# Starting the first score units during the projection phase on one PSUM bank pair, and moving the normalised-token copy from GpSimd to VectorE

A Trainium2 kernel in raw Bass, reviewed for correctness before it was run.

## The reference

~~~python
import numpy as np
import jax
import jax.numpy as jnp
def _softmax(x, axis=-1):
    return jax.nn.softmax(x, axis=axis)
def _gelu(x):
    return jax.nn.gelu(x, approximate=True)
def _silu(x):
    return jax.nn.silu(x)
def _sigmoid(x):
    return jax.nn.sigmoid(x)
def _layernorm(x, axis=-1, eps=1e-05):
    m = jnp.mean(x, axis=axis, keepdims=True)
    v = jnp.var(x, axis=axis, keepdims=True)
    return (x - m) / jnp.sqrt(v + eps)
def _scatter_add(tgt, idx, src, axis=0):
    return tgt.at[idx].add(src)
def _segment_sum(src, seg, n):
    return jax.ops.segment_sum(src, seg, n)
kernel_name = 'mk_audio_tower_d1_tok_audfeat512_r4_00b314'
def setup_inputs(seed: int=0):
    np.random.seed(seed)
    _w = jnp.asarray
    def _rec_inputs():
        import jax
        import jax.numpy as jnp
        _rk = jax.random.key(seed)
        x = -0.000125008 + 0.999885 * jax.random.normal(jax.random.fold_in(_rk, 1), (4, 750, 64), jnp.float32)
        return x
    x = _rec_inputs()
    def _L0_tok_setup():
        import jax, jax.numpy as jnp
        import numpy as np
        CONTEXT = 5
        STRIDE = 1
        DILATION = 1
        PADDING = 0
        key = jax.random.key(seed)
        k1, k2, k3 = jax.random.split(key, 3)
        B, T, D, O = (32, 1024, 64, 128)
        x = jax.random.normal(k1, (B, T, D), dtype=jnp.float32)
        W = jax.random.normal(k2, (O, CONTEXT * D), dtype=jnp.float32) * 0.02
        b = jax.random.normal(k3, (O,), dtype=jnp.float32) * 0.02
        return {'x': x, 'W': W, 'b': b}
    _L0_tok_all = _L0_tok_setup()
    _L0_tok_in = {k: v for k, v in _L0_tok_all.items() if k in ('W', 'b')}
    del _L0_tok_all
    def _L0_attn_setup():
        import jax, jax.numpy as jnp
        import numpy as np
        from math import sqrt
        key = jax.random.key(seed)
        k1, k2, k3, k4 = jax.random.split(key, 4)
        bs, N, D, H = (2, 1024, 128, 8)
        z = jax.random.normal(k1, (bs, N, D), dtype=jnp.float32)
        w_qkv = jax.random.normal(k2, (3 * D, D), dtype=jnp.float32) * (1.0 / sqrt(D))
        w_agg = jax.random.normal(k3, (D, D), dtype=jnp.float32) * (1.0 / sqrt(D))
        b_agg = jax.random.normal(k4, (D,), dtype=jnp.float32) * 0.01
        return {'z': z, 'w_qkv': w_qkv, 'w_agg': w_agg, 'b_agg': b_agg}
    _L0_attn_all = _L0_attn_setup()
    _L0_attn_in = {k: v for k, v in _L0_attn_all.items() if k in ('w_qkv', 'w_agg', 'b_agg')}
    del _L0_attn_all
    def _L0_ffn_setup():
        import jax, jax.numpy as jnp
        import numpy as np
        B, N, D, E = (8, 2048, 128, 8)
        H = 2 * D
        key = jax.random.key(seed)
        ks = jax.random.split(key, 7)
        s = 0.02
        return {'x': jax.random.normal(ks[0], (B, N, D), dtype=jnp.float32), 'W1': jax.random.normal(ks[1], (E, D, H), dtype=jnp.float32) * s, 'b1': jnp.zeros((E, H), dtype=jnp.float32), 'W2': jax.random.normal(ks[2], (E, H, D), dtype=jnp.float32) * s, 'b2': jnp.zeros((E, D), dtype=jnp.float32), 'Wg': jax.random.normal(ks[3], (D, E), dtype=jnp.float32) * s, 'bg': jnp.zeros((E,), dtype=jnp.float32)}
    _L0_ffn_all = _L0_ffn_setup()
    _L0_ffn_in = {k: v for k, v in _L0_ffn_all.items() if k in ('W1', 'b1', 'W2', 'b2', 'Wg', 'bg')}
    del _L0_ffn_all
    return {'x': x, 'L0_tok_W': _L0_tok_in['W'], 'L0_tok_b': _L0_tok_in['b'], 'L0_attn_w_qkv': _L0_attn_in['w_qkv'], 'L0_attn_w_agg': _L0_attn_in['w_agg'], 'L0_attn_b_agg': _L0_attn_in['b_agg'], 'L0_ffn_W1': _L0_ffn_in['W1'], 'L0_ffn_b1': _L0_ffn_in['b1'], 'L0_ffn_W2': _L0_ffn_in['W2'], 'L0_ffn_b2': _L0_ffn_in['b2'], 'L0_ffn_Wg': _L0_ffn_in['Wg'], 'L0_ffn_bg': _L0_ffn_in['bg']}
def reference(x, L0_tok_W, L0_tok_b, L0_attn_w_qkv, L0_attn_w_agg, L0_attn_b_agg, L0_ffn_W1, L0_ffn_b1, L0_ffn_W2, L0_ffn_b2, L0_ffn_Wg, L0_ffn_bg):
    import jax
    import jax.numpy as jnp
    def _L0_tok_ref(x, W, b):
        import jax, jax.numpy as jnp
        import numpy as np
        CONTEXT = 5
        STRIDE = 1
        DILATION = 1
        PADDING = 0
        B, T, D = x.shape
        O = W.shape[0]
        kernel = W.reshape(O, CONTEXT, D).transpose(1, 2, 0)
        out = jax.lax.conv_general_dilated(x, kernel, window_strides=(STRIDE,), padding=[(PADDING, PADDING)], rhs_dilation=(DILATION,), dimension_numbers=('NHC', 'HIO', 'NHC'))
        return out + b
    def _L0_attn_ref(z, w_qkv, w_agg, b_agg):
        import jax, jax.numpy as jnp
        import numpy as np
        from math import sqrt
        bs, N, D = z.shape
        H = 8
        Dh = D // H
        qkv = jnp.einsum('bnd,ed->bne', z, w_qkv).reshape(bs, N, 3, H, Dh)
        q, k, v = jnp.moveaxis(qkv, 2, 0)
        q = q.transpose(0, 2, 1, 3)
        k = k.transpose(0, 2, 1, 3)
        v = v.transpose(0, 2, 1, 3)
        scores = jnp.einsum('bhnd,bhmd->bhnm', q, k) / sqrt(Dh)
        attn = jax.nn.softmax(scores, axis=-1)
        sa = jnp.einsum('bhnm,bhmd->bhnd', attn, v)
        sa = sa.transpose(0, 2, 1, 3).reshape(bs, N, H * Dh)
        out = jnp.einsum('bnd,ed->bne', sa, w_agg) + b_agg
        return out
    def _L0_ffn_ref(x, W1, b1, W2, b2, Wg, bg):
        import jax, jax.numpy as jnp
        import numpy as np
        B, N, D, E = (8, 2048, 128, 8)
        H = 2 * D
        Bs, Ns, Ds = x.shape
        xf = x.reshape(Bs * Ns, Ds)
        logits = xf @ Wg + bg
        idx = jnp.argmax(logits, axis=-1)
        out = jnp.zeros_like(xf)
        num_experts = W1.shape[0]
        for e in range(num_experts):
            h = jax.nn.relu(xf @ W1[e] + b1[e])
            y = h @ W2[e] + b2[e]
            out = jnp.where((idx == e)[:, None], y, out)
        return out.reshape(Bs, Ns, Ds)
    h = _L0_tok_ref(x, L0_tok_W, L0_tok_b)
    h = h + _L0_attn_ref(_layernorm(h, axis=-1), L0_attn_w_qkv, L0_attn_w_agg, L0_attn_b_agg)
    h = h + _L0_ffn_ref(_layernorm(h, axis=-1), L0_ffn_W1, L0_ffn_b1, L0_ffn_W2, L0_ffn_b2, L0_ffn_Wg, L0_ffn_bg)
    return h
_drawn_inputs = setup_inputs
def setup_inputs(seed=0):
    import zlib
    import numpy as np
    out = dict(_drawn_inputs(seed))
    spreads = {'L0_ffn_b1': (0.0, 0.1), 'L0_ffn_b2': (0.0, 0.1), 'L0_ffn_bg': (0.0, 0.1)}
    factors = {}
    for name, (base, spread) in spreads.items():
        noise = np.random.default_rng([zlib.crc32(name.encode()), seed]).standard_normal(out[name].shape)
        drawn = base * np.exp(spread * noise) if base else spread * noise
        out[name] = jnp.asarray(drawn.astype(out[name].dtype))
    for name, factor in factors.items():
        out[name] = (out[name] * factor).astype(out[name].dtype)
    return out
~~~

## The kernel before

This version passed the check below.

Parts that the change does not touch are left out, as marked.

~~~python
import struct
from contextlib import ExitStack
import concourse.bass as bass
from concourse import mybir
def _program(nc, x, tok_w, tok_b, w_qkv, w_agg, b_agg, w1, b1, w2, b2, wg, bg, out):
    F32, BF16 = mybir.dt.float32, mybir.dt.bfloat16
    I32, U32 = mybir.dt.int32, mybir.dt.uint32
    ALU, ACT, AX = mybir.AluOpType, mybir.ActivationFunctionType, mybir.AxisListType
    P = 128
    B, T, D = x.shape
    O = tok_w.shape[0]
    CTX = tok_w.shape[1] // D
    L = T - CTX + 1
    H, DH = 8, O // 8
    E, _, HID = w1.shape
    NT = -(-L // P)
    LAST = L - (NT - 1) * P
    LP = NT * P
    HALF = L // 2
    G = 4
    NG = B * H // G
    GB = H // G
    NPART, NPROD = 3, 6
    KR = NPROD * DH
    TT = B * NT
    FT = ((B * L + E * (P - 1)) // P + 1) // 2 * 2
    NPAIR = FT // 2
    ROW = 2 * O + 1
    HC = HID // P
    EPS = 1e-5
    SCALE = float(DH) ** -0.5
    XLAST = T - (NT - 1) * P
    assert O == P and 2 * D == P and L == 2 * HALF and GB == 2 and NT == 6 and HC == 2
    Q_RUNS = [(0, 0, 3), (3, 0, 2), (5, 0, 1)]
    K_RUNS = [(0, 0, 1), (1, 0, 1), (2, 0, 1), (3, 1, 1), (4, 1, 1), (5, 2, 1)]
    parts_dram = nc.dram_tensor("parts_scratch", (2, B, H, NPART * DH, L), BF16).ap()
    xs_dram = nc.dram_tensor("sorted_tokens", (FT * P, ROW), F32).ap()
    ctx = ExitStack()
    with ctx:
        def sb(name, shape, dt=F32):
            return ctx.enter_context(nc.sbuf_tensor(name, shape, dt))
        def sem(name):
            return ctx.enter_context(nc.semaphore(name))
        ps = ctx.enter_context(nc.psum_tensor("ps", [P, 8 * 512], F32))
# ... lines 45 to 98 left out
        RING_F = 4
# ... lines 100 to 133 left out
        hb_done = sem("hb_done")
        max_ps, max_done, msplit, msplit_chain = sem("max_ps"), sem("max_done"), sem("msplit"), sem("msplit_chain")
        mrow_ps, mrow_done = sem("mrow_ps"), sem("mrow_done")
        mrows_a, mrows_b = sem("mrows_a"), sem("mrows_b")
# ... lines 138 to 141 left out
        z2t_ps, z2t_done, log_ps, log_done = sem("z2t_ps"), sem("z2t_done"), sem("log_ps"), sem("log_done")
        ln2_chain, var2_done, rstd2_done, z2_done = sem("ln2_chain"), sem("var2_done"), sem("rstd2_done"), sem("z2_done")
        pow_chain, pow2_chain = sem("pow_chain"), sem("pow2_chain")
        parts_free = sem("parts_free")
        zc_done, wg_loaded, experts_loaded = sem("zc_done"), sem("wg_loaded"), sem("experts_loaded")
        r_chain, r_hot_done, rank_ps, pos_done, expert_done = (
            sem("r_chain"), sem("r_hot_done"), sem("rank_ps"), sem("pos_done"), sem("expert_done"))
        scattered, fxt_ps, fxt_done = sem("scattered"), sem("fxt_ps"), sem("fxt_done")
        fx_loaded = [sem(f"fx_loaded{u}") for u in range(2)]
        fr_loaded, out_stored = ([sem(f"{n}{u}") for u in range(RING_F)] for n in ("fr_loaded", "out_stored"))
        fh_ps, fh_done, fht_ps, fht_done = sem("fh_ps"), sem("fh_done"), sem("fht_ps"), sem("fht_done")
        fy_ps, fy_done = sem("fy_ps"), sem("fy_done")
        fy_chain = sem("fy_chain")
        turns = sem("turns")
        fill_done, filled, ids_done = sem("fill_done"), sem("filled"), sem("ids_done")
        krow_done, krows_done, r_consts = sem("krow_done"), sem("krows_done"), sem("r_consts")
        EXP_FREE, PV_FREE = 3, 3
        ONE_FREE = 1
        FY_FREE = 4
        assert NPAIR % RING_F == 0 and NPAIR > 2 * RING_F
        UNITS = NT * G
        X_STEP = {1: 7, 0: 17}
        SETS = 2 * NT
        PAIRS = G * SETS
        STACK = 16 * (len(Q_RUNS) + len(K_RUNS))
        HS = NT // 2
        HSTEPS = SETS
        NCONST = 11
        def krows(t):
            return P if t < NT - 1 else LAST
        def x_bank(half, first=False):
            return bank(4 if first else 4 + (2 * X_STEP[half] + 1) % 3)
        def experts_from(engine, regs, q, n):
            engine.reg_load(regs[0:n], r_expi[0:1, bass.ds(2 * q, n)])
            e = [engine.snap(reg, min_val=0, max_val=E - 1) for reg in regs[0:n]]
            return [e[k:k + 2] for k in range(0, n, 2)]
        block = ctx.enter_context(nc.Block())
        @block.sync
        def _(sp):
            def load_x(b):
                for k, n in ((0, XLAST), (1, XLAST - 1)):
                    sp.dma_start(x_in[:, 0:NT - 1, k * D:(k + 1) * D],
                                     x[b, k:k + (NT - 1) * P, :].rearrange("(t p) d -> p t d", p=P)).then_inc(x_loaded, 16)
                    sp.dma_start(x_in[0:n, NT - 1, k * D:(k + 1) * D],
                                     x[b, k + (NT - 1) * P:T, :]).then_inc(x_loaded, 16)
            sp.sem_inc(parts_free, ONE_FREE)
            sp.sem_inc(stack_loaded, ONE_FREE)
            sp.wait_ge(x_pad, 1)
            load_x(0)
# ... lines 191 to 198 left out
            def next_x(b):
                sp.wait_ge(xt_ps, b)
                sp.sem_inc(turns, 1)
                load_x(b)
            def stack_thirds(b):
# ... lines 204 to 217 left out
                sp.sem_inc(parts_free, 1)
                sp.wait_ge(stack_loaded, STACK * b + ONE_FREE)
                sp.sem_inc(turns, 1)
                for a, dst, runs in ((0, qstack, Q_RUNS), (1, kstack, K_RUNS)):
# ... lines 222 to 233 left out
            with sp.Fori(B - 3, B) as b:
                stack_thirds(b)
            def max_rows(half, grp, n_done):
                cols, s = ((0, 3 * P), mrows_a) if half == 0 else ((3 * P, L), mrows_b)
                sp.wait_ge(mrow_done, n_done)
# ... lines 239 to 245 left out
            def load_o(b):
                sp.dma_start(o_bat[:, :, :], o_all[:, bass.ds(b * GB, GB), :]).then_inc(o_loaded, 16)
            EB = E // B
            def load_experts(i):
# ... lines 250 to 265 left out
            with sp.Fori(1, B) as b:
                sp.wait_ge(ot_ps, b)
                sp.sem_inc(turns, 1)
                sp.wait_ge(o_done, ONE_FREE + 2 * GB * (b + 1))
                sp.sem_inc(turns, 1)
                load_o(b)
# ... lines 272 to 274 left out
            def load_pair(q, u, m):
                sp.dma_start(f_x[:, u, :, :], xs_dram[bass.ds(q * 2 * P, 2 * P), 0:O].rearrange("(k p) n -> p k n", p=P)
                             ).then_inc(fx_loaded[u], 16)
            def load_residual(q, u, m, free=True):
                if free:
                    sp.wait_ge(out_stored[u], 32 * m)
# ... lines 281 to 292 left out
            AHEAD = 3
# ... lines 294 to 305 left out
        def _(pool):
            nc.gpsimd.memset(ident[:], 0.0).then_inc(consts, 1)
            pool.wait_ge(consts, 1)
            nc.gpsimd.affine_select(out=ident[:], in_=ident[:], compare_op=ALU.not_equal, fill=1.0, base=0,
                                    pattern=[[-1, P]], channel_multiplier=1).then_inc(consts, 1)
            nc.gpsimd.memset(xt[:, LP:LP + 8], 0.0).then_inc(consts, 1)
            nc.gpsimd.memset(minus_half[:], -0.5).then_inc(consts, 1)
            nc.gpsimd.memset(ones[:], 1.0).then_inc(consts, 1)
            nc.gpsimd.memset(r_zero[:], 0.0).then_inc(consts, 1)
            nc.gpsimd.memset(v_grp[:], 0.0).then_inc(consts, 1)
            nc.gpsimd.memset(negmax[:], 0.0).then_inc(consts, 1)
            pool.wait_ge(consts, 8)
            nc.gpsimd.tensor_copy(identb[:], ident[:]).then_inc(consts, 1)
            nc.gpsimd.memset(v_grp[:, :, :, DH:DH + 1], 1.0).then_inc(consts, 1)
            nc.gpsimd.memset(o_all[:, :, L:LP], 1.0).then_inc(consts, 1)
            def deviations(b, var, chain, done):
                pool.wait_ge(var, b + 1)
                nc.gpsimd.tensor_tensor(rstd[:], veps[:], minus_half[:], ALU.pow).then_inc(chain, 1)
                pool.wait_ge(chain, b + 1)
                nc.gpsimd.tensor_tensor(nmr[:], nmean[:], rstd[:], ALU.mult).then_inc(done, 1)
            def residual_bias(b):
                pool.wait_ge(w_loaded, 16 * 5)
# ... lines 328 to 334 left out
            nc.gpsimd.iota(r_e8[:], pattern=[[-1, E]], base=E, channel_multiplier=0,
                           allow_small_or_imprecise_dtypes=True).then_inc(r_consts, 1)
            nc.gpsimd.iota(r_lim[:], pattern=[[P, TT + 1]], base=0, channel_multiplier=0,
                           allow_small_or_imprecise_dtypes=True).then_inc(r_consts, 1)
            nc.gpsimd.iota(r_tile_no[:], pattern=[[1, FT]], base=0, channel_multiplier=0,
                           allow_small_or_imprecise_dtypes=True).then_inc(r_consts, 1)
            nc.gpsimd.memset(r_valid[:], 1.0).then_inc(r_consts, 1)
            pool.wait_ge(r_consts, 4)
            nc.gpsimd.affine_select(out=r_valid[:, NT - 1:TT:NT], in_=r_valid[:, NT - 1:TT:NT], compare_op=ALU.is_ge,
# ... lines 344 to 347 left out
            pool.wait_ge(xt_ps, B)
            nc.gpsimd.memset(fill[:, 0:ROW - 1], 0.0).then_inc(fill_done, 1)
            nc.gpsimd.memset(fill[:, ROW - 1:ROW].bitcast(I32), B * L).then_inc(fill_done, 1)
            def split_maxima(half, grp, idx):
                pool.wait_ge(max_done, UNITS * grp + HS * G * (half + 1))
                pool.sem_inc(turns, 1)
                src, dst = negmax[:, half, :, :], mparts[:, half, :, :]
                nc.gpsimd.tensor_copy(dst[:, :, 0:G], src).then_inc(msplit_chain, 1)
                pool.wait_ge(msplit_chain, 3 * idx + 1)
                nc.gpsimd.tensor_tensor(negr[:], src, dst[:, :, 0:G], ALU.subtract).then_inc(msplit_chain, 1)
                pool.wait_ge(msplit_chain, 3 * idx + 2)
                pool.sem_inc(turns, 1)
                nc.gpsimd.tensor_copy(dst[:, :, G:2 * G], negr[:]).then_inc(msplit_chain, 1)
                pool.wait_ge(msplit_chain, 3 * idx + 3)
                nc.gpsimd.tensor_tensor(dst[:, :, 2 * G:3 * G], negr[:], dst[:, :, G:2 * G],
                                        ALU.subtract).then_inc(msplit, 1)
            def copy_values(grp, t):
                nc.gpsimd.tensor_copy(v_grp[:, t, :, 0:DH],
                                      v_all[:, grp, t, :].rearrange("p (h d) -> p h d", h=G)).then_inc(vgrp_done, 1)
            pool.wait_ge(v_done, 1)
            for t in range(NT):
                copy_values(0, t)
            split_maxima(0, 0, 0)
            split_maxima(1, 0, 1)
            with pool.Fori(0, NG - 1) as g:
                split_maxima(0, g + 1, 2 * g + 2)
                for t in range(NT):
                    if t == NT - 2:
                        split_maxima(1, g + 1, 2 * g + 3)
                    pool.wait_ge(pv_done, SETS * g + PV_FREE + NT + t + 1)
                    pool.sem_inc(turns, 1)
                    copy_values(g + 1, t)
            pool.wait_ge(pv_done, PV_FREE + SETS * (NG - 1))
            nc.gpsimd.iota(rows[:, :, ROW - 1].bitcast(I32), pattern=[[L, B], [P, NT]], base=0,
                           channel_multiplier=1).then_inc(ids_done, 1)
            def copy_z(b):
                nc.gpsimd.tensor_copy(rows[:, bass.ds(b * NT, NT), 0:O], z[:]).then_inc(zc_done, 1)
            pool.sem_inc(zc_done, ONE_FREE)
            deviations(0, var2_done, pow2_chain, rstd2_done)
            with pool.Fori(0, B - 1) as b:
                pool.wait_ge(z2_done, b + 1)
                pool.sem_inc(turns, 1)
                deviations(b + 1, var2_done, pow2_chain, rstd2_done)
                copy_z(b)
            pool.wait_ge(z2_done, B)
            copy_z(B - 1)
            pool.wait_ge(zc_done, ONE_FREE + B)
            pool.wait_ge(ids_done, 1)
            pool.wait_ge(filled, 16 * NG)
            pool.wait_ge(pos_done, 1)
            for t in range(TT):
                n = krows(t % NT)
                pool.indirect_dma_start(out=xs_dram[:, :],
                                        out_offset=bass.IndirectOffsetOnAxis(ap=r_posi[0:n, t:t + 1], axis=0),
                                        in_=rows[0:n, t, :], in_offset=None).then_inc(scattered, 16)
            def scatter_out(q, u):
                for k in range(2):
                    pool.wait_ge(fy_done, FY_FREE + 2 * q + k + 1)
                    pool.sem_inc(turns, 1)
                    pool.indirect_dma_start(out=out.rearrange("b l n -> (b l) n"),
                                            out_offset=bass.IndirectOffsetOnAxis(
                                                ap=f_r[:, u, k, O:O + 1].bitcast(U32), axis=0),
                                            in_=f_y[:, u, k, :], in_offset=None, bounds_check=B * L - 1,
                                            oob_is_err=False).then_inc(out_stored[u], 16)
            with pool.Fori(0, NPAIR // RING_F) as j:
                for u in range(RING_F):
                    scatter_out(RING_F * j + u, u)
        @block.scalar
        def _(act):
            def copy_xt(b):
                act.wait_ge(xt_ps, b + 1)
                nc.scalar.copy(xt[:, 0:LP], ps[:, 0:LP]).then_inc(xt_done, 1)
            def normalise(b, src, ready, done):
                act.wait_ge(ready, b + 1)
# ... lines 422 to 425 left out
            def copy_zt(b):
                act.wait_ge(zt_ps, b + 1)
                nc.scalar.copy(zt[:], ps[:, 4 * 512:4 * 512 + LP]).then_inc(zt_done, 1)
            def qkv_copies(b):
                act.wait_ge(parts_free, b + 1)
# ... lines 431 to 436 left out
                nc.scalar.copy(v_all[:, bass.ds(b * GB, GB), :, :].rearrange("p g t n -> p t g n"),
                               ps[:, 4 * 512:4 * 512 + LP].rearrange("p (t g n) -> p t g n", t=NT, g=GB)
                               ).then_inc(v_done, 1)
            def second_thirds(b):
                for a in range(2):
                    act.wait_ge(rest_done, 2 * b + a + 1)
                    nc.scalar.copy(parts[:, a, 1, :], rest[:, a, :]).then_inc(mid_done, 1)
            def h_tile(t):
# ... lines 445 to 467 left out
            act.sem_inc(o_done, ONE_FREE)
            def copy_max_rows(half, idx, first=False):
                act.wait_ge(mrow_ps, idx + 1)
                nc.scalar.copy(mrows[:, half, :],
                               x_bank(half, first).bitcast(BF16)[0:NPART * G, 0:HS * P]).then_inc(mrow_done, 1)
            def exponentials(g, s, last=False):
                n = krows((s % HSTEPS) // 2)
                for a in range(2):
# ... lines 476 to 487 left out
            def copy_outputs(g, half):
                act.wait_ge(pv_done, SETS * g + PV_FREE + NT * (half + 1))
                nc.scalar.copy(o_all[:, g, half * HALF:(half + 1) * HALF], bank(7, HALF)).then_inc(o_done, 1)
            copy_max_rows(0, 0, first=True)
            act.wait_ge(parts_free, B + 1)
# ... lines 493 to 505 left out
            with act.Fori(0, B) as b:
                act.wait_ge(zc_done, ONE_FREE + b)
                normalise(b, residual_tile, rstd2_done, z2_done)
                act.wait_ge(z2t_ps, b + 1)
                nc.scalar.copy(zt[:], ps[:, 4 * 512:4 * 512 + LP]).then_inc(z2t_done, 1)
            def copy_tokens(q, u):
                act.wait_ge(fxt_ps, q + 1)
# ... lines 513 to 529 left out
        def _(dve):
            def ln_stats(b, src, chain, var):
                dve.sem_inc(turns, 1)
                for t in range(NT):
                    last = nc.vector.bn_stats(stats[:, t, :], src(b * NT + t))
                last.then_inc(chain, 1)
                dve.wait_ge(chain, 2 * b + 1)
                dve.sem_inc(turns, 1)
                for t in range(NT):
                    last = nc.vector.bn_aggr(mv[:, t, :], stats[:, t, :])
                last.then_inc(chain, 1)
                dve.wait_ge(chain, 2 * b + 2)
                nc.vector.tensor_scalar(veps[:], mv[:, :, 1], EPS, None, ALU.add)
                nc.vector.tensor_scalar(nmean[:], mv[:, :, 0], -1.0, None, ALU.mult).then_inc(var, 1)
            nc.vector.memset(x_in[:, NT - 1, :], 0.0).then_inc(x_pad, 1)
            def add_conv_bias(b):
                dve.wait_ge(conv_ps, b + 1)
                nc.vector.tensor_tensor(hres[:, bass.ds(b * NT, NT), :],
                                        ps[:, 2 * 512:2 * 512 + LP].rearrange("p (t n) -> p t n", t=NT),
                                        tokb_bc[:].rearrange("p (a n) -> p a n", a=1).to_broadcast([P, NT, O]),
                                        ALU.add).then_inc(h_done, 1)
                dve.wait_ge(h_done, b + 1)
                ln_stats(b, lambda t: hres[:, t, :], ln_chain, var_done)
            def thirds(b):
                for a, first in enumerate((6, 0)):
                    dve.wait_ge(hi_done, 2 * b + a + 1)
                    nc.vector.tensor_tensor(rest[:, a, :].rearrange("p (c n) -> p c n", c=2),
                                            ps[:, first * 512:(first + 2) * 512].rearrange("p (c n) -> p c n", c=2)[:, :, 0:HALF],
                                            parts[:, a, 0, :].rearrange("p (c n) -> p c n", c=2),
                                            ALU.subtract).then_inc(rest_done, 1)
                for a in range(2):
                    dve.wait_ge(mid_done, 2 * b + a + 1)
                    nc.vector.tensor_tensor(parts[:, a, 2, :], rest[:, a, :], parts[:, a, 1, :],
                                            ALU.subtract).then_inc(lo_done, 1)
            dve.wait_ge(w_loaded, 16 * 5)
            add_conv_bias(0)
            nc.vector.memset(kf[KR:KR + NPART, 0:HALF], two_bf16_ones).then_inc(krow_done, 1)
            with dve.Fori(0, B - 1) as b:
                dve.wait_ge(rstd_done, b + 1)
                add_conv_bias(b + 1)
                thirds(b)
            thirds(B - 1)
            def maxima(grp):
                for s in range(UNITS):
                    t, h = s // G, s % G
                    first = 2 * (s % 2)
                    n = krows(t)
                    dve.wait_ge(max_ps, UNITS * grp + s + 1)
                    nc.vector.tensor_reduce(negmax[0:n, t // HS, t % HS, h:h + 1],
                                            ps[0:n, first * 512:(first + 2) * 512].rearrange("p (c n) -> p c n", c=2)[:, :, 0:HALF],
                                            axis=AX.XY, op=ALU.max, negate=True).then_inc(max_done, 1)
            dve.wait_ge(consts, NCONST)
            maxima(0)
            with dve.Fori(0, NG - 1) as g:
                maxima(g + 1)
            def normalise(b):
                dve.wait_ge(ot_ps, b + 1)
                heads = ps[:, 0:NT * H * 32].rearrange("p (a n) -> p a n", n=32)
                nc.vector.reciprocal(rden, heads[:, :, DH]).then_inc(rden_done, 1)
                dve.wait_ge(rden_done, b + 1)
                nc.vector.tensor_tensor(on.rearrange("p t (h d) -> p (t h) d", d=DH), heads[:, :, 0:DH],
                                        rden.rearrange("p (a n) -> p a n", n=1).to_broadcast([P, NT * H, DH]),
                                        ALU.mult).then_inc(on_done, 1)
            def copy_ont(b):
                dve.wait_ge(ont_ps, b + 1)
                nc.vector.tensor_copy(ont, ps[:, 0:LP]).then_inc(ont_done, 1)
            def add_residual(b):
                dve.wait_ge(agg_ps, b + 1)
                h = hres[:, bass.ds(b * NT, NT), :]
                nc.vector.tensor_tensor(rows[:, bass.ds(b * NT, NT), O:2 * O],
                                        ps[:, 2 * 512:2 * 512 + LP].rearrange("p (t n) -> p t n", t=NT), h,
                                        ALU.add).then_inc(h2_done, 1)
            def router_logits(b):
                dve.wait_ge(log_ps, b + 1)
                nc.vector.tensor_tensor(logits[:, bass.ds(b * NT, NT), :],
                                        bank(6, NT * E).rearrange("p (t e) -> p t e", e=E),
                                        bg_bc[:].rearrange("p (a e) -> p a e", a=1).to_broadcast([P, NT, E]),
                                        ALU.add).then_inc(log_done, 1)
            def layer_norm_2(b):
                dve.wait_ge(h2_done, b + 1)
                ln_stats(b, lambda t: rows[:, t, O:2 * O], ln2_chain, var2_done)
            dve.wait_ge(hb_done, B)
            dve.wait_ge(wg_loaded, 16 * 2)
            for b in range(2):
                normalise(b)
                copy_ont(b)
                add_residual(b)
                if b == 1:
                    dve.wait_ge(rstd2_done, 1)
                layer_norm_2(b)
            with dve.Fori(0, B - 2) as b:
                normalise(b + 2)
                copy_ont(b + 2)
                router_logits(b)
                add_residual(b + 2)
                dve.wait_ge(rstd2_done, b + 2)
                layer_norm_2(b + 2)
            for b in range(B - 2, B):
                router_logits(b)
            chain = [0]
            def link(ins):
                chain[0] += 1
                ins.then_inc(r_chain, 1)
                dve.wait_ge(r_chain, chain[0])
            def over_e(ap, n):
                return ap.rearrange("p (n a) -> p n a", a=1).to_broadcast([P, n, E])
            dve.wait_ge(r_consts, 6)
            dve.wait_ge(log_done, B)
            link(nc.vector.tensor_reduce(r_max[:], logits, axis=AX.X, op=ALU.max))
            link(nc.vector.tensor_tensor(r_cand[:], logits, over_e(r_max[:], TT), ALU.is_equal))
            link(nc.vector.tensor_tensor(r_cand[:], r_cand[:], r_e8[:].rearrange("p (a e) -> p a e", a=1)
                                         .to_broadcast([P, TT, E]), ALU.mult))
            link(nc.vector.tensor_reduce(r_max[:], r_cand[:], axis=AX.X, op=ALU.max))
            link(nc.vector.tensor_tensor(r_hot[:], r_cand[:], over_e(r_max[:], TT), ALU.is_equal))
            nc.vector.tensor_tensor(r_hot[:], r_hot[:], over_e(r_valid[:], TT), ALU.mult).then_inc(r_hot_done, 1)
            dve.wait_ge(rank_ps, 1)
            totals = bank(1, TT * E).rearrange("p (t e) -> p e t", e=E)
# ... lines 647 to 705 left out
        def _(pe):
# ... lines 707 to 716 left out
            def transpose_x(b):
# ... lines 718 to 720 left out
                last.then_inc(xt_ps, 1)
            def convolve(b, first=False):
                pe.wait_ge(xt_done, b + 1)
                if not first:
                    pe.wait_ge(h_done, b)
                for t in range(NT):
                    dst = ps[:, 2 * 512 + t * P:2 * 512 + (t + 1) * P]
# ... lines 728 to 732 left out
            def transpose_z(b):
                pe.wait_ge(z_done, b + 1)
                for t in range(NT):
                    last = nc.tensor.transpose(ps[:, 4 * 512 + t * P:4 * 512 + (t + 1) * P], z[:, t, :], ident[:])
                last.then_inc(zt_ps, 1)
            def project(b, b_x):
                pe.wait_ge(zt_done, b + 1)
                pe.wait_ge(xt_done, b_x + 1)
                for a, (done, first) in enumerate(((q_ps, 6), (k_ps, 0))):
                    for c in range(2):
                        last = nc.tensor.matmul(bank(first + c, HALF), w_proj[:, a * P:(a + 1) * P],
                                                zt[:, c * HALF:(c + 1) * HALF], start=True, stop=True)
                    last.then_inc(done, 1)
                for t in range(NT):
                    last = nc.tensor.matmul(ps[:, 4 * 512 + t * P:4 * 512 + (t + 1) * P], zt[:, t * P:(t + 1) * P],
                                            w_proj[:, 2 * P:3 * P], start=True, stop=True)
                last.then_inc(v_ps, 1)
            pe.wait_ge(consts, NCONST)
            transpose_x(0)
            transpose_weights()
            convolve(0, first=True)
            transpose_x(1)
            convolve(1)
            with pe.Fori(0, B - 2) as b:
                transpose_z(b)
                transpose_x(b + 2)
                project(b, b + 2)
                convolve(b + 2)
                pe.wait_ge(v_done, b + 1)
                pe.wait_ge(rest_done, 2 * b + 2)
            transpose_z(B - 2)
            project(B - 2, B - 1)
            pe.wait_ge(v_done, B - 1)
            pe.wait_ge(rest_done, 2 * B - 2)
            transpose_z(B - 1)
            project(B - 1, B - 1)
            def score_unit(s, grp, first=False):
                t, head = s // G, grp * G + s % G
                if not (first and s < 2):
                    pe.wait_ge(max_done, UNITS * grp + s - 1)
                n = krows(t)
                for c in range(2):
                    last = nc.tensor.matmul(ps[0:n, (2 * (s % 2) + c) * 512:(2 * (s % 2) + c) * 512 + HALF],
                                            qstack[0:KR, head, t * P:t * P + n],
                                            kstack[0:KR, head, c * HALF:(c + 1) * HALF], start=True, stop=True)
                last.then_inc(max_ps, 1)
            def transpose_maxima(half, g, first=False):
                pe.wait_ge(msplit, 2 * g + (2 if half else 3))
                if not first:
                    pe.wait_ge(exp_done, PAIRS * g + 2 * X_STEP[half] + 2)
                for t in range(HS):
                    last = nc.tensor.transpose(x_bank(half, first).bitcast(BF16)[0:NPART * G, t * P:(t + 1) * P],
                                               mparts[:, half, t, :], identb[:])
                last.then_inc(mrow_ps, 1)
            def transposed_scores(g, k):
                half, t, head = k // (2 * HSTEPS), k % (2 * HSTEPS) // G, g * G + k % G
                n = krows(t)
                if k == 0:
                    pe.wait_ge(mrows_a, 16 * NPART * (g + 1))
                if k == 2 * HSTEPS:
                    pe.wait_ge(mrows_b, 16 * NPART * (g + 1))
                pe.wait_ge(exp_done, PAIRS * g + k + 1)
                nc.tensor.matmul(ps[0:n, (4 + k % 3) * 512:(4 + k % 3) * 512 + HALF],
                                 kstack[0:KR + NPART, head, t * P:t * P + n],
                                 qstack[0:KR + NPART, head, half * HALF:(half + 1) * HALF],
                                 start=True, stop=True).then_inc(score_ps, 1)
            def value_products(g, n):
                half, t = n // NT, n % NT
                rows = krows(t)
                pe.wait_ge(exp_done, PAIRS * g + G * (n + 1) + EXP_FREE)
                if half == 0:
# ... lines 804 to 806 left out
                for h in range(G):
                    last = nc.tensor.matmul(ps[32 * h:32 * (h + 1), 7 * 512:7 * 512 + HALF], v_grp[0:rows, t, h, :],
                                            probs[0:rows, (G * n + h) % 12, :], start=(t == 0), stop=(t == NT - 1))
                last.then_inc(pv_done, 1)
            def step(g, s, last=False, before=None):
                transposed_scores(g, 2 * s)
                if s == X_STEP[1]:
                    transpose_maxima(1, g)
                if s == X_STEP[0] and not last:
                    transpose_maxima(0, g)
                if s % 2 == 1 and s > 1:
                    value_products(g, (s - 1) // 2 - 1)
                if s == 1 and before is not None:
                    value_products(before, SETS - 1)
                if s == X_STEP[1]:
                    pe.wait_ge(mrow_done, 2 * g + 2)
                if s == X_STEP[0] and not last:
                    pe.wait_ge(mrow_done, 2 * g + 3)
                transposed_scores(g, 2 * s + 1)
            slot_reg, next_reg = pe.alloc_register("slot"), pe.alloc_register("next_slot")
            pe.sem_inc(pv_done, PV_FREE)
            pe.wait_ge(stack_loaded, STACK + ONE_FREE)
            pe.wait_ge(rest_done, 2 * B)
            pe.wait_ge(v_done, B)
            for s in range(UNITS - 2):
                score_unit(s, 0, first=True)
                if s == UNITS - 8:
                    transpose_maxima(0, -1, first=True)
            pe.wait_ge(stack_loaded, STACK * B + ONE_FREE)
            pe.wait_ge(krow_done, 1)
            pe.wait_ge(krows_done, 16)
            pe.wait_ge(lo_done, 2 * B)
            for s in range(2):
                step(0, s)
                score_unit(UNITS - 2 + s, 0)
            with pe.Fori(0, NG - 1) as g:
                for s in range(2, HSTEPS):
                    step(g, s)
                    score_unit(s - 2, g + 1)
                pe.reg_mov(slot_reg, g)
                g_again = pe.snap(slot_reg, min_val=0, max_val=NG - 2)
                for s in range(HSTEPS, UNITS):
                    step(g_again, s)
                    score_unit(s - 2, g_again + 1)
                pe.reg_mov(next_reg, g_again + 1)
                g_next = pe.snap(next_reg, min_val=1, max_val=NG - 1)
                for s in range(2):
                    step(g_next, s, before=g_again)
                    score_unit(UNITS - 2 + s, g_next)
            def transpose_o(b, first=False):
                if not first:
                    pe.wait_ge(h2_done, b)
                pe.wait_ge(o_loaded, 16 * (b + 1))
# ... lines 860 to 875 left out
            def transpose_z2(b):
                pe.wait_ge(z2_done, b + 1)
                for t in range(NT):
                    last = nc.tensor.transpose(ps[:, 4 * 512 + t * P:4 * 512 + (t + 1) * P], z[:, t, :], ident[:])
# ... lines 880 to 886 left out
            C_STEPS = {4: (transpose_o, 0), 7: (transpose_on, 0), 9: (output_projection, 0),
                       13: (transpose_o, 1), 16: (transpose_on, 1), 18: (output_projection, 1)}
            for s in range(2, UNITS):
                step(NG - 1, s, last=True)
                if s in C_STEPS:
                    part, b = C_STEPS[s]
                    if s == 4:
                        pe.wait_ge(max_done, UNITS * NG)
                        part(b, first=True)
                    else:
                        part(b)
            value_products(NG - 1, SETS - 1)
            pe.wait_ge(o_done, ONE_FREE + 2 * NG)
            with pe.Fori(0, B - 2) as b:
                transpose_o(b + 2)
# ... lines 902 to 911 left out
            nc.tensor.matmul(bank(0, TT * E), tri[:], hot, start=True, stop=True)
            nc.tensor.matmul(bank(1, TT * E), ones[:], hot, start=True, stop=True).then_inc(rank_ps, 1)
            pe.wait_ge(expert_done, 1)
            pe.wait_ge(experts_loaded, 16 * 5 * B)
            expert_regs = [pe.alloc_register(f"pe_expert{i}") for i in range(8)]
            def transpose_tokens(q, u, m, first=False):
                if not first:
                    pe.wait_ge(fxt_done, q)
# ... lines 920 to 936 left out
            def second_layer(q, u, e):
# ... lines 938 to 943 left out
                last.then_inc(fy_ps, 1)
            def pair(q, u, m, e_next, e_before, tokens=True):
                if tokens:
                    transpose_tokens(q + 2, u, m + 1)
# ... lines 948 to 966 left out
_INS = ["x", "L0_tok_W", "L0_tok_b", "L0_attn_w_qkv", "L0_attn_w_agg", "L0_attn_b_agg",
        "L0_ffn_W1", "L0_ffn_b1", "L0_ffn_W2", "L0_ffn_b2", "L0_ffn_Wg", "L0_ffn_bg"]
def kernel(**inputs):
# ... lines 970 to 975 left out
    for name in _INS:
        a = _np.ascontiguousarray(inputs[name])
        arrays[f"in_{name}"] = a
        args.append(nc.dram_tensor(f"in_{name}", a.shape, _mybir.dt.from_np(a.dtype), kind="ExternalInput").ap())
# ... lines 980 to 982 left out
    out = nc.dram_tensor("out", shape, _mybir.dt.float32, kind="ExternalOutput").ap()
# ... lines 984 to 986 left out
~~~

## The change

The first group's score maxima used to start only after all four batches had been projected. The change runs the first eight score units around the last batch's projection, on banks 2 and 3 alone. A shared helper, `unit_banks`, gives each unit its bank pair and the `max_done` count it must wait for. VectorE interleaves those reductions with its remaining bf16-split work, and it also takes over `copy_z` from GpSimd.

~~~diff
--- before.py
+++ after.py
@@ -159,8 +159,9 @@
         ONE_FREE = 1
         FY_FREE = 4
         assert NPAIR % RING_F == 0 and NPAIR > 2 * RING_F
         UNITS = NT * G
+        EARLY = 8
         X_STEP = {1: 7, 0: 17}
         SETS = 2 * NT
         PAIRS = G * SETS
         STACK = 16 * (len(Q_RUNS) + len(K_RUNS))
@@ -168,8 +169,16 @@
         HSTEPS = SETS
         NCONST = 11
         def krows(t):
             return P if t < NT - 1 else LAST
+        def unit_banks(s, first=False):
+            if first and s < EARLY:
+                return 1, s
+            if first and s == EARLY:
+                return 0, 0
+            if first and s == EARLY + 1:
+                return 1, EARLY
+            return s % 2, s - 1
         def x_bank(half, first=False):
             return bank(4 if first else 4 + (2 * X_STEP[half] + 1) % 3)
         def experts_from(engine, regs, q, n):
             engine.reg_load(regs[0:n], r_expi[0:1, bass.ds(2 * q, n)])
@@ -379,19 +388,13 @@
                     copy_values(g + 1, t)
             pool.wait_ge(pv_done, PV_FREE + SETS * (NG - 1))
             nc.gpsimd.iota(rows[:, :, ROW - 1].bitcast(I32), pattern=[[L, B], [P, NT]], base=0,
                            channel_multiplier=1).then_inc(ids_done, 1)
-            def copy_z(b):
-                nc.gpsimd.tensor_copy(rows[:, bass.ds(b * NT, NT), 0:O], z[:]).then_inc(zc_done, 1)
-            pool.sem_inc(zc_done, ONE_FREE)
             deviations(0, var2_done, pow2_chain, rstd2_done)
             with pool.Fori(0, B - 1) as b:
                 pool.wait_ge(z2_done, b + 1)
                 pool.sem_inc(turns, 1)
                 deviations(b + 1, var2_done, pow2_chain, rstd2_done)
-                copy_z(b)
-            pool.wait_ge(z2_done, B)
-            copy_z(B - 1)
             pool.wait_ge(zc_done, ONE_FREE + B)
             pool.wait_ge(ids_done, 1)
             pool.wait_ge(filled, 16 * NG)
             pool.wait_ge(pos_done, 1)
@@ -549,38 +552,48 @@
                                         tokb_bc[:].rearrange("p (a n) -> p a n", a=1).to_broadcast([P, NT, O]),
                                         ALU.add).then_inc(h_done, 1)
                 dve.wait_ge(h_done, b + 1)
                 ln_stats(b, lambda t: hres[:, t, :], ln_chain, var_done)
-            def thirds(b):
+            def rests(b):
                 for a, first in enumerate((6, 0)):
                     dve.wait_ge(hi_done, 2 * b + a + 1)
                     nc.vector.tensor_tensor(rest[:, a, :].rearrange("p (c n) -> p c n", c=2),
                                             ps[:, first * 512:(first + 2) * 512].rearrange("p (c n) -> p c n", c=2)[:, :, 0:HALF],
                                             parts[:, a, 0, :].rearrange("p (c n) -> p c n", c=2),
                                             ALU.subtract).then_inc(rest_done, 1)
+            def last_thirds(b):
                 for a in range(2):
                     dve.wait_ge(mid_done, 2 * b + a + 1)
                     nc.vector.tensor_tensor(parts[:, a, 2, :], rest[:, a, :], parts[:, a, 1, :],
                                             ALU.subtract).then_inc(lo_done, 1)
+            def thirds(b):
+                rests(b)
+                last_thirds(b)
             dve.wait_ge(w_loaded, 16 * 5)
             add_conv_bias(0)
             nc.vector.memset(kf[KR:KR + NPART, 0:HALF], two_bf16_ones).then_inc(krow_done, 1)
-            with dve.Fori(0, B - 1) as b:
-                dve.wait_ge(rstd_done, b + 1)
-                add_conv_bias(b + 1)
-                thirds(b)
-            thirds(B - 1)
-            def maxima(grp):
-                for s in range(UNITS):
+            def maxima(grp, units=range(UNITS), first_group=False):
+                for s in units:
                     t, h = s // G, s % G
-                    first = 2 * (s % 2)
+                    first = 2 * unit_banks(s, first_group)[0]
                     n = krows(t)
                     dve.wait_ge(max_ps, UNITS * grp + s + 1)
                     nc.vector.tensor_reduce(negmax[0:n, t // HS, t % HS, h:h + 1],
                                             ps[0:n, first * 512:(first + 2) * 512].rearrange("p (c n) -> p c n", c=2)[:, :, 0:HALF],
                                             axis=AX.XY, op=ALU.max, negate=True).then_inc(max_done, 1)
+            with dve.Fori(0, B - 2) as b:
+                dve.wait_ge(rstd_done, b + 1)
+                add_conv_bias(b + 1)
+                thirds(b)
+            dve.wait_ge(rstd_done, B - 1)
+            add_conv_bias(B - 1)
+            rests(B - 2)
             dve.wait_ge(consts, NCONST)
-            maxima(0)
+            maxima(0, range(0, EARLY // 2), True)
+            last_thirds(B - 2)
+            maxima(0, range(EARLY // 2, EARLY), True)
+            thirds(B - 1)
+            maxima(0, range(EARLY, UNITS), True)
             with dve.Fori(0, NG - 1) as g:
                 maxima(g + 1)
             def normalise(b):
                 dve.wait_ge(ot_ps, b + 1)
@@ -604,13 +617,18 @@
                 nc.vector.tensor_tensor(logits[:, bass.ds(b * NT, NT), :],
                                         bank(6, NT * E).rearrange("p (t e) -> p t e", e=E),
                                         bg_bc[:].rearrange("p (a e) -> p a e", a=1).to_broadcast([P, NT, E]),
                                         ALU.add).then_inc(log_done, 1)
+            def copy_z(b):
+                dve.wait_ge(z2_done, b + 1)
+                dve.sem_inc(turns, 1)
+                nc.vector.tensor_copy(rows[:, bass.ds(b * NT, NT), 0:O], z[:]).then_inc(zc_done, 1)
             def layer_norm_2(b):
                 dve.wait_ge(h2_done, b + 1)
                 ln_stats(b, lambda t: rows[:, t, O:2 * O], ln2_chain, var2_done)
             dve.wait_ge(hb_done, B)
             dve.wait_ge(wg_loaded, 16 * 2)
+            dve.sem_inc(zc_done, ONE_FREE)
             for b in range(2):
                 normalise(b)
                 copy_ont(b)
                 add_residual(b)
@@ -618,14 +636,16 @@
                     dve.wait_ge(rstd2_done, 1)
                 layer_norm_2(b)
             with dve.Fori(0, B - 2) as b:
                 normalise(b + 2)
+                copy_z(b)
                 copy_ont(b + 2)
                 router_logits(b)
                 add_residual(b + 2)
                 dve.wait_ge(rstd2_done, b + 2)
                 layer_norm_2(b + 2)
             for b in range(B - 2, B):
+                copy_z(b)
                 router_logits(b)
             chain = [0]
             def link(ins):
                 chain[0] += 1
@@ -759,21 +779,16 @@
                 project(b, b + 2)
                 convolve(b + 2)
                 pe.wait_ge(v_done, b + 1)
                 pe.wait_ge(rest_done, 2 * b + 2)
-            transpose_z(B - 2)
-            project(B - 2, B - 1)
-            pe.wait_ge(v_done, B - 1)
-            pe.wait_ge(rest_done, 2 * B - 2)
-            transpose_z(B - 1)
-            project(B - 1, B - 1)
             def score_unit(s, grp, first=False):
                 t, head = s // G, grp * G + s % G
-                if not (first and s < 2):
-                    pe.wait_ge(max_done, UNITS * grp + s - 1)
+                pair, before = unit_banks(s, first)
+                if before:
+                    pe.wait_ge(max_done, UNITS * grp + before)
                 n = krows(t)
                 for c in range(2):
-                    last = nc.tensor.matmul(ps[0:n, (2 * (s % 2) + c) * 512:(2 * (s % 2) + c) * 512 + HALF],
+                    last = nc.tensor.matmul(ps[0:n, (2 * pair + c) * 512:(2 * pair + c) * 512 + HALF],
                                             qstack[0:KR, head, t * P:t * P + n],
                                             kstack[0:KR, head, c * HALF:(c + 1) * HALF], start=True, stop=True)
                 last.then_inc(max_ps, 1)
             def transpose_maxima(half, g, first=False):
@@ -824,12 +839,23 @@
                     pe.wait_ge(mrow_done, 2 * g + 3)
                 transposed_scores(g, 2 * s + 1)
             slot_reg, next_reg = pe.alloc_register("slot"), pe.alloc_register("next_slot")
             pe.sem_inc(pv_done, PV_FREE)
+            transpose_z(B - 2)
+            project(B - 2, B - 1)
             pe.wait_ge(stack_loaded, STACK + ONE_FREE)
+            pe.wait_ge(h_done, B)
+            for s in range(EARLY // 2):
+                score_unit(s, 0, first=True)
+            pe.wait_ge(v_done, B - 1)
+            pe.wait_ge(rest_done, 2 * B - 2)
+            transpose_z(B - 1)
+            project(B - 1, B - 1)
+            for s in range(EARLY // 2, EARLY):
+                score_unit(s, 0, first=True)
             pe.wait_ge(rest_done, 2 * B)
             pe.wait_ge(v_done, B)
-            for s in range(UNITS - 2):
+            for s in range(EARLY, UNITS - 2):
                 score_unit(s, 0, first=True)
                 if s == UNITS - 8:
                     transpose_maxima(0, -1, first=True)
             pe.wait_ge(stack_loaded, STACK * B + ONE_FREE)
~~~

## The check

The check is the build for the chip, then a run in the instruction-level simulator with its race detector on. The run must end, and the outputs must be finite and agree with the reference within bounds. The ways it can end:

A. it passes
B. a data race: two accesses to the same memory (SBUF, PSUM or DRAM) that nothing orders, a PSUM bank conflict among them
C. a semaphore race: a wait that different increments can meet, or an increment or clear that is not ordered with a wait and can change what the wait sees
D. deadlock or hang: instructions wait on each other for ever, whether the build finds the cycle, the simulator stops, or the run times out
E. NaN or inf turns up in an output or on the way
F. wrong values: finite, but they differ from the reference by more than the check allows
G. a read of memory that was never written or still holds another tile's data, or an access out of bounds
H. the build refuses the kernel: no space, an operand or instruction that the hardware rules do not allow, or a check of the builder such as low-precision accumulation
I. the chip stops the program with an error

## The review, before the run

Constants: B=4, NT=6, G=4, UNITS=24, NG=8, EARLY=8.

**Early units, banks 2 and 3.** The last earlier reader is `add_conv_bias(3)`. `pe.wait_ge(h_done, B)` covers it. Units 1 to 7 get `before = s`, so each waits for the previous unit's reduction on the same pair. Safe.

**Handover to alternating pairs.** Unit 8 uses banks 0 and 1 with no `max_done` wait. Its earlier readers are `rests(3)` and the ACT copies, covered by `rest_done` 8. Unit 9 waits for 8 (unit 7 reduced), unit 10 for 9, unit 11 for 10. DVE calls the same helper, so both engines agree on the banks. Units 22 and 23, called without `first`, give the same pairs. Safe.

**Projection of batch 3.** `transpose_z(3)` and `project(3, 3)` still follow `v_done` 3 and `rest_done` 6. Safe.

**Deadlock in the new order.**
- DVE runs `rests(2)`, units 0–3, `last_thirds(2)`, units 4–7, `thirds(3)`, then the rest.
- PE runs `project(2)`, units 0–3, `project(3)`, units 4–7.
- `rests(2)` needs only `project(2)` and its ACT copies.
- `qkv_copies(3)` needs `parts_free` 4, which follows `last_thirds(2)`; that depends on `mid_done`, not on units 4–7.
- `stack_loaded` for batch 0 depends on `thirds(0)`.

No cycle found.

**`copy_z` on DVE.** ACT `normalise(1)` needs `zc_done` 2, from `copy_z(0)`, which comes after DVE `normalise(2)` and `ot_ps` 3. PE reaches `transpose_o(2)` without needing z2 of batch 1. `zc_done` totals 1+4, matching the pool wait `ONE_FREE + B`. ACT still waits for both `zc_done` and `z2t_ps` before overwriting `z`. The columns 0:O are disjoint from those of `add_residual` and the ids. Safe.

**Later groups: the place of least trust.** The old guard was `if not (first and s < 2): pe.wait_ge(max_done, UNITS * grp + s - 1)`. For `grp >= 1` and `s == 1` it waited for `UNITS * grp`.

The new guard is `if before:`, and `unit_banks(1)` returns `(1, 0)`. The helper's 0 means "no wait" for first-group units 0 and 8. Here it is a real offset, meaning "all of the previous group". The test is false, so `score_unit(1, g + 1)` emits no wait. Unit 0 has `before = -1`, which is truthy, and waits for `UNITS * grp - 1`; that proves only unit 22 of the previous group reduced.

Unit 23 of group g and unit 1 of group g+1 both use pair 1, banks 2 and 3. Take g=0:
- PE emits unit 23, `step(0, 2)`, unit 0 (wait `max_done` 23), `step(0, 3)`, then unit 1, which overwrites banks 2 and 3.
- DVE's reduction of unit 23, the 24th increment, need not have finished.

Other orderings between the two:
- `transposed_scores` 4 to 7 wait on `exp_done`. Those exponentials use the half-0 maxima, which need only units 0–11.
- `value_products(0, 0)` needs probabilities and values. Pool copies group 0's values before either `split_maxima`.
- `split_maxima(1, 0)` does wait for 24, but PE consumes that `msplit` only at step 7.
- The next PE wait on `max_done` is unit 2's, for 25, which is too late.

So a PE write and a DVE read of the same PSUM bytes are unordered, once per trip of `pe.Fori(0, NG - 1)`. The Trainium skill's PSUM page says that engines overlapping on one bank and quadrant collide and that nothing arbitrates between them. About two steps of PE work separate the accesses, so the values may still come out right. A detector that follows ordering should report the pair anyway.

**Numerics and build.** The arithmetic is unchanged; `tensor_copy` of fp32 in SBUF is legal on VectorE; `negmax` is filled before `consts` reaches 11.

Chances: A 7%, B 85%, C 2%, D 3%, E 0.5%, F 1%, G 0.5%, H 0.5%, I 0.5%.

Forecast: B

## The result

The version failed with a data race.

~~~text
PsumBankConflict: PSUM bank conflict (core 0): PE WRITE(ps) and the earlier DVE READ(ps) both use PSUM bank 2, partitions 0-31, and nothing orders them: the earlier instruction is DVE instruction #102 and engine PE is only synchronized with DVE instructions through #101. Two engines may not access one 2048-byte PSUM bank within the same 32-partition quadrant at the same time, reads included and whether or not their bytes overlap (here partitions 0-105 on DVE and 0-127 on PE): the bank is one single-ported RAM per partition and the hardware does not arbitrate. On trn2 the NEFF runs to completion and NRT reports TRAINIUM_NC_ERROR_TYPE_PSUM_COLLISION (NRT_EXEC_COMPLETED_WITH_ERR, code 1004), a colliding read can return corrupted data and a colliding Activation or DVE write is mostly dropped; measured for every pairing of a PE write, an Activation read or write and a DVE read or write in one block, clean across quadrants and across banks. Order the two with a semaphore wait, or put them on different banks. (neuron-cc's scheduler fences such pairs, in a pass concourse does not run; Tile serializes the accesses to each PSUM bank.)
Prior Instruction I-1826 : DVE TensorReduce wait:S[max_ps]>=24 out=[dt.float32@negmax_set+23:[[24, 106], [1, 1]]] in=[dt.float32@ps_set+1024:[[4096, 106], [512, 2], [1, 373]]] op=AluOpType.max axis=AxisListType.XY negate=True  update:S[max_done]++1
Current Instruction I-2998 :  PE Matmult out=[dt.float32@ps_set+1024:[[4096, 128], [1, 373]]] in=[dt.bfloat16@kstack_set:R[PE_tmp_2994][[23872, 96], [1, 373]], dt.bfloat16@qstack_set:R[PE_tmp_2996][[23872, 96], [1, 128]]] start_tensor_calc=True stop_tensor_calc=True tile_size=(128, 128) tile_position=(0, 0) 
~~~

## The repair

A later version passed the same check. Against the failing version:

~~~diff
--- before.py
+++ after.py
@@ -166,21 +166,21 @@
         PAIRS = G * SETS
         STACK = 16 * (len(Q_RUNS) + len(K_RUNS))
         HS = NT // 2
         HSTEPS = SETS
         NCONST = 11
         def krows(t):
             return P if t < NT - 1 else LAST
         def unit_banks(s, first=False):
             if first and s < EARLY:
-                return 1, s
+                return 1, s or None
             if first and s == EARLY:
-                return 0, 0
+                return 0, None
             if first and s == EARLY + 1:
                 return 1, EARLY
             return s % 2, s - 1
         def x_bank(half, first=False):
             return bank(4 if first else 4 + (2 * X_STEP[half] + 1) % 3)
         def experts_from(engine, regs, q, n):
             engine.reg_load(regs[0:n], r_expi[0:1, bass.ds(2 * q, n)])
             e = [engine.snap(reg, min_val=0, max_val=E - 1) for reg in regs[0:n]]
             return [e[k:k + 2] for k in range(0, n, 2)]
@@ -777,19 +777,19 @@
                 transpose_z(b)
                 transpose_x(b + 2)
                 project(b, b + 2)
                 convolve(b + 2)
                 pe.wait_ge(v_done, b + 1)
                 pe.wait_ge(rest_done, 2 * b + 2)
             def score_unit(s, grp, first=False):
                 t, head = s // G, grp * G + s % G
                 pair, before = unit_banks(s, first)
-                if before:
+                if before is not None:
                     pe.wait_ge(max_done, UNITS * grp + before)
                 n = krows(t)
                 for c in range(2):
                     last = nc.tensor.matmul(ps[0:n, (2 * pair + c) * 512:(2 * pair + c) * 512 + HALF],
                                             qstack[0:KR, head, t * P:t * P + n],
                                             kstack[0:KR, head, c * HALF:(c + 1) * HALF], start=True, stop=True)
                 last.then_inc(max_ps, 1)
             def transpose_maxima(half, g, first=False):
                 pe.wait_ge(msplit, 2 * g + (2 if half else 3))
~~~

## Which parts matter

Each of these was run through the same check:

- only the part of the repair at lines 175 to 177 (from `return 1, s`) of the failing version: failed with a data race, as before
- only the part of the repair at lines 786 to 786 (from `if before:`) of the failing version: passed the check

## Why

The fault is the guard `if before:` in `score_unit`, together with the final `return s % 2, s - 1` of `unit_banks`. For `s == 1` outside the early start, the helper returns `(1, 0)`. In the first group, 0 stands for "no earlier maxima reduction on this pair, no wait". In a later group it is an offset that should give a wait for `UNITS * grp`. The truth test treats both as "no wait". The old guard, `if not (first and s < 2)`, skipped the wait only for the first group's units 0 and 1.

The order of events for g = 0 is as follows.
- PE leaves the prologue with unit 23 of group 0, on pair 1, which is banks 2 and 3.
- The loop runs `step(0, 2)`, then unit 0 of group 1. Its `before` is -1, which is true, so it waits for 24 - 1 = 23 increments of `max_done`. That covers unit 22's reduction.
- PE runs `step(0, 3)` and then unit 1 of group 1, which waits for nothing and writes banks 2 and 3.
- The reduction of unit 23 is the 24th increment, and no wait has covered it. PE's next `max_done` wait is unit 2's, for 25.

The message fits this count. The DVE instruction waits for `max_ps` at 24 = 24·0 + 23 + 1, reads 106 partitions (`LAST`), and writes `negmax_set+23`, so it is unit 23 of group 0. The PE write goes to `ps_set+1024`, which is bank 2. It contracts 96 rows (`KR`) and writes 128 partitions, so it is a `score_unit` matmul on pair 1. Only unit 1 of group 1 fits, because unit 3 comes after unit 2's wait for 25. "Only synchronized with DVE instructions through #101" matches unit 0's wait for 23, with #102 as the next reduction.

By the same arithmetic, every trip of `pe.Fori(0, NG - 1)` lacks this wait. The run stopped at the first conflict, so the later trips are not run.

The runs of parts decide which line matters. Changing only `if before:` to `if before is not None:` passes. Unit 1 of every later group then waits for `UNITS * grp`, so unit 23's reduction has finished before its banks are written. This is a real ordering and restores the wait the earlier version had. With that line alone, the first group's units 0 and 8 wait for `max_done >= 0`, which is already met.

Changing only the helper (`s or None` and `return 0, None`) fails as before. It alters units 0 and 8 of the first group, which were already skipped, and leaves the last return giving 0 to a truth test. In the full repair those lines only drop two empty waits and make the meaning explicit.

The early start itself, the bank handover and the move of `copy_z` to VectorE are not at fault, since all three remain in the version that passed. The evidence does not show how far apart in time the read and the write fell, or whether the failing version's values would have been wrong.

## On a chip

Yes, if the two accesses overlap in time: the Trainium skill's PSUM page says that a TensorE write and a VectorE read of one bank and quadrant are not arbitrated, that the run ends with status 1004, and that colliding reads mostly return wrong data. If the write landed wholly before the read, the code shows that the reduction would take unit 1's scores as unit 23's. No run shown tells how often either would happen on a chip.

## The review in hindsight

The review named the cause and chose the right letter. The deciding step was comparing the old guard with the new one for `grp >= 1` and `s == 1`, and seeing that the helper's 0 has two meanings: "Here it is a real offset, meaning 'all of the previous group'."

It then closed the other ways the order might have held. Unit 0's -1 gives a wait for 23 and proves only unit 22, which the tool's "through #101" bears out. The `msplit` path that needs all 24 maxima is first consumed by PE at step 7, and unit 2's wait for 25 comes too late. The example it took, g = 0 with unit 23 against unit 1 on banks 2 and 3, is the pair the tool reported. The runs show no flaw in its argument. Its remark that the values might still come out right remains unsettled.

## What to carry to other kernels

When a helper replaces an explicit guard, evaluate it for every caller at the edge indices, not only in the new special case. Do not decide whether to wait by the truth of a count; give "no wait" a value of its own, such as None, and test `is not None`: an offset of 0 becomes a real count once a group base is added. For each reuse of a PSUM bank, name the last access by each other engine and find the wait whose count includes it; a wait one increment short leaves that access unordered unless another wait covers it.
